# A change to a kernel

A Trainium2 kernel in raw Bass for eight cores. Each change is traced through the code before it is run; then its result is given, and at the end why.

## The inputs

The reference program's inputs, by name, type and shape, before any split over the cores:

~~~text
L0_attn_tokens: float32 [16, 2048, 1024]
L0_attn_norm_w: float32 [1024]
L0_attn_W_in: float32 [256, 1024]
L0_attn_b_in: float32 [256]
L0_attn_W_out: float32 [1024, 256]
L0_attn_b_out: float32 [1024]
L0_attn_W_skip: float32 [1024, 1024]
L0_attn_b_skip: float32 [1024]
L0_attn_log_decay: float32 [256]
L0_ffn_w1: float32 [4096, 1024]
L0_ffn_conv_w: float32 [4096, 1, 3]
L0_ffn_conv_b: float32 [4096]
L0_ffn_w2: float32 [1024, 4096]
L1_attn_wq: float32 [1024, 1024]
L1_attn_wk: float32 [1024, 1024]
L1_attn_wv: float32 [1024, 1024]
L1_attn_wo: float32 [1024, 1024]
L1_ffn_U1: float32 [1024, 256]
L1_ffn_V1: float32 [256, 4096]
L1_ffn_b1: float32 [4096]
L1_ffn_U2: float32 [4096, 256]
L1_ffn_V2: float32 [256, 1024]
L1_ffn_b2: float32 [1024]
~~~

## The kernel

This version passes the check below. Parts that the changes do not touch are left out, as marked.

~~~python
import contextlib
import numpy as np
import concourse.bass as bass
import concourse.mybir as mybir
from concourse.bass_utils import run_bass_kernel_spmd
F32 = mybir.dt.float32
BF16 = mybir.dt.bfloat16
F16 = mybir.dt.float16
FP8 = mybir.dt.float8e4
I16 = mybir.dt.int16
AF = mybir.ActivationFunctionType
ALU = mybir.AluOpType
AX = mybir.AxisListType
NCORE = 8
B, S, D = 16, 2048, 1024
BPC = B // NCORE
TOK = BPC * S
NT = TOK // 128
NW = TOK // 512
MAGIC = 1536.0
BIG = 1.0e30
XR = 12
XT = 14
class Own:
    def __init__(self, sem):
        self.sem, self.n = sem, 0
    def step(self):
        self.n += 1
        return self.sem, 1
    def last(self):
        return self.sem, self.n
class Signals:
    def __init__(self, nc, stk):
        def sem(name):
            return stk.enter_context(nc.semaphore(name))
        def sems(name, n):
            return [sem("%s%d" % (name, i)) for i in range(n)]
        self.own_v, self.own_g = sem("own_v"), sem("own_g")
        self.con_v, self.con_s, self.con_g = sem("con_v"), sem("con_s"), sem("con_g")
        self.ld_const, self.ld_win, self.ld_wout = sem("ld_const"), sem("ld_win"), sem("ld_wout")
        self.ld_wsk = sems("ld_wsk", 2)
        self.ld_low, self.ld_up, self.ld_rank = sem("ld_low"), sem("ld_up"), sem("ld_rank")
        self.ld_conv, self.ld_edge, self.ld_mask = sem("ld_conv"), sem("ld_edge"), sem("ld_mask")
        self.xio = sems("xio", XT)
        self.tile_io = sems("tile_io", 8)
        self.w_load = sems("w_load", 8)
        self.v_out, self.c_out = sems("v_out", 2), sems("c_out", 2)
        self.v_in = sems("v_in", 6)
        self.w_read, self.w_done = sem("w_read"), sem("w_done")
        self.w_acc, self.w_tot, self.w_mean = sem("w_acc"), sem("w_tot"), sem("w_mean")
        self.x_aggr, self.x_small, self.x_norm = sem("x_aggr"), sem("x_small"), sem("x_norm")
        self.x_turn, self.x_take = sem("x_turn"), sem("x_take")
        self.y_mm, self.y_pre, self.y_ln = sem("y_mm"), sem("y_pre"), sem("y_ln")
        self.y_small, self.y_scaled, self.y_done = sem("y_small"), sem("y_scaled"), sem("y_done")
        self.a_up, self.a_u, self.a_scan = sem("a_up"), sem("a_u"), sem("a_scan")
        self.a_sb, self.a_skip = sem("a_sb"), sem("a_skip")
        self.q_mean, self.q_cen, self.q_max = sem("q_mean"), sem("q_cen"), sem("q_max")
        self.q_scale, self.q_z, self.q_int = sem("q_scale"), sem("q_z"), sem("q_int")
        self.q_turn, self.q_take = sem("q_turn"), sem("q_take")
        self.c_up, self.c_mid, self.c_tap = sem("c_up"), sem("c_mid"), sem("c_tap")
        self.c_silu, self.c_edge, self.c_ext = sem("c_silu"), sem("c_edge"), sem("c_ext")
        self.c_fold, self.c_maxT, self.c_qmax = sem("c_fold"), sem("c_maxT"), sem("c_qmax")
        self.c_rep, self.c_s2, self.c_qs = sem("c_rep"), sem("c_s2"), sem("c_qs")
        self.c_u, self.c_r, self.c_int = sem("c_u"), sem("c_r"), sem("c_int")
        self.c_down, self.c_pst, self.c_pv = sem("c_down"), sem("c_pst"), sem("c_pv")
        self.c_tl, self.c_res = sem("c_tl"), sem("c_res")
        self.e_v, self.e_g, self.e_s, self.e_p = sem("e_v"), sem("e_g"), sem("e_s"), sem("e_p")
# ... lines 68 to 75 left out
        self.o_pm, self.o_tl, self.o_x3 = sem("o_pm"), sem("o_tl"), sem("o_x3")
        self.f_p, self.f_pT, self.f_h = sem("f_p"), sem("f_pT"), sem("f_h")
        self.f_hs, self.f_q, self.f_qv, self.f_qs = sem("f_hs"), sem("f_q"), sem("f_qv"), sem("f_qs")
class Dram:
    def __init__(self, nc):
# ... lines 81 to 102 left out
        self.v1 = ext("f_v1d", [256, 4096])
        self.u2 = ext("f_u2d", [4096, 256])
        self.v2 = ext("f_v2d", [256, 1024])
# ... lines 106 to 109 left out
class Memory:
# ... lines 111 to 121 left out
    def common(self, stk):
        def sb(name, shape, dt):
            return stk.enter_context(self.nc.sbuf_tensor(name, shape, dt))
        self.ident = sb("ident", [128, 128], BF16)
        self.identf = sb("identf", [128, 128], F32)
        self.idh = sb("idh", [128, 128], F16)
# ... lines 128 to 167 left out
        def sb(name, shape, dt):
            return stk.enter_context(self.nc.sbuf_tensor(name, shape, dt))
# ... lines 170 to 204 left out
    def ffn(self, stk):
        def sb(name, shape, dt):
            return stk.enter_context(self.nc.sbuf_tensor(name, shape, dt))
# ... lines 208 to 210 left out
        self.czt = sb("c_zt", [128, 1024], F16)
# ... lines 212 to 219 left out
        ur = sb("c_ur", [128, 2, 4, 128], F16)
# ... lines 221 to 227 left out
        self.ve = sb("c_ve", [48, 9], F32)
# ... lines 229 to 235 left out
        self.xe = self.cxr[1][0:48]
        self.ze = self.uf[0][0:48].rearrange("p c t -> p (c t)").bitcast(F16)
# ... lines 238 to 246 left out
    def attention(self, stk):
        def sb(name, shape, dt):
            return stk.enter_context(self.nc.sbuf_tensor(name, shape, dt))
# ... lines 250 to 262 left out
        self.bzt = [sb("b_zt%d" % i, [128, 1024], F16) for i in range(2)]
        self.vg += [sb("b_vg%d" % i, [128, 16, 65], BF16) for i in range(3, 6)]
        self.pr.append(sb("b_pr1", [128, 4, 128], BF16))
# ... lines 266 to 270 left out
        self.pr += [sb("b_pr%d" % i, [128, 4, 128], BF16) for i in range(2, 6)]
        self.cx = [sb("b_cx%d" % i, [128, 16, 64], F32) for i in range(2)]
        self.prT = [sb("b_prT%d" % i, [128, 8, 128], BF16) for i in range(2)]
        self.psPP = ps("b_psPP", [128, 1024], F32)
        self.psP = [self.psPP[:, 512 * i:512 * (i + 1)] for i in range(2)]
        bank = ps("b_psX", [128, 512], F32)
        self.psP.append(ps("b_psP2", [128, 512], F32)[:])
        self.hpsT = self.psP[2].bitcast(BF16).rearrange("p (c t) -> p c t", c=8)
        self.psS = [ps("b_psS%d" % i, [128, 4, 128], F32) for i in range(2)]
        self.bpsT = ps("b_psT", [128, 8, 128], BF16)
        psA = ps("b_psA", [128, 512], F32)
        self.bpsX = bank[:].bitcast(F16).rearrange("p (c t) -> p c t", c=8)
        self.psA = [b[:, 0:260].rearrange("p (j d) -> p j d", j=4) for b in (psA, bank)]
    def tail(self, stk):
        def sb(name, shape, dt):
            return stk.enter_context(self.nc.sbuf_tensor(name, shape, dt))
        def ps(name, shape, dt):
            return stk.enter_context(self.nc.psum_tensor(name, shape, dt))
        self.u1 = sb("f_u1", [128, 8, 256], BF16)
        self.v1 = sb("f_v1", [128, 2, 4096], BF16)
        self.u2 = self.spare[:, 0:16384].bitcast(BF16).rearrange("p (c n) -> p c n", n=256)
# ... lines 292 to 314 stand in the diff
        self.fpsT = ps("f_psT", [128, 8, 128], BF16)
def x_loaded(n):
    return 32 * (n // XR) + 16
def x_stored(n):
    return 32 * (n // XR) + 32
def fx_base(slot):
    return 32 * len(range(slot, NT, XR)) if slot < XR else 0
def fx_loaded(n):
    return fx_base(n % XT) + 32 * (n // XT) + 16
def fx_stored(n):
    return fx_base(n % XT) + 32 * (n // XT) + 32
def r_loaded(n):
    return 32 * (n // 2) + 16
def r_stored(n):
    return 32 * (n // 2) + 32
def c_loaded(n):
    base = (128, 128, 128, 128, 512, 512, 64, 64)[n % 8]
    return base + 16 * (n // 8) + 16
class Pieces:
    def __init__(self, steps, slots, lag, loads, reads, rounds):
        self.steps, self.slots, self.lag = steps, slots, lag
# ... lines 336 to 364 left out
def load_piece(E, m, s, p, ring, src, j, first=()):
# ... lines 366 to 368 left out
        for sem, value in first:
            E.wait_ge(sem, value)
    elif p.steps[old][0] == "sum":
# ... lines 372 to 374 left out
    E.dma_start(out=ring[j % p.slots], in_=src[w][n]).then_inc(s.w_load[j % p.slots], 16)
# ... lines 376 to 383 left out
        E.activation(integers(st), st, AF.Identity, scale=rs[:, w:w + 1])._wait_ge(
            s.w_mean, mean[w]).then_inc(s.w_read, 1)
# ... lines 386 to 393 left out
def mean_sums(E, s, p, acc, n, no, w):
    E.reduce_sum(acc[:, 32:33], acc[:, 0:n], axis=AX.X)._wait_ge(
# ... lines 396 to 408 left out
def scan_sync(E, m, s, d):
# ... lines 410 to 412 left out
    def fetch(n):
        if n >= XR:
            E.wait_ge(s.xio[n % XR], x_stored(n - XR))
        E.dma_start(out=m.axs[n % XR][:], in_=x_t[n]).then_inc(s.xio[n % XR], 16)
    for n in range(4):
        fetch(n)
    E.dma_start(out=m.st_in[:], in_=d.w_in_t.rearrange("(c p) n -> p c n", p=128)).then_inc(
        s.ld_win, 16)
    for j in range(2):
        E.dma_start(out=m.st_sk[:, 4 * j:4 * j + 4, :], in_=wsk_r[:, 4 * j:4 * j + 4, :]).then_inc(
            s.ld_wsk[j], 16)
    E.dma_start(out=m.st_out[:], in_=d.w_out_t.rearrange("(c p) e -> p c e", p=128)).then_inc(
        s.ld_wout, 16)
    for n in range(4, 12):
        fetch(n)
    E.dma_start(out=m.cw[:], in_=d.conv_w[:]).then_inc(s.ld_conv, 16)
    E.dma_start(out=m.cb[:], in_=d.conv_b[:]).then_inc(s.ld_conv, 16)
    for n in range(NT + 4):
        if n >= 4 and n + 8 < NT:
            fetch(n + 8)
# ... lines 433 to 453 left out
        E.dma_start(out=dst, in_=src).then_inc(s.ld_const, 16)
# ... lines 455 to 478 left out
        E.dma_start(out=y_t[n], in_=m.axs[n % XR][:]).then_inc(s.xio[n % XR], 16)
# ... lines 480 to 710 left out
def measure_vector(E, m, s, own, i, k):
# ... lines 712 to 723 left out
    if i in (3, 5, 7, 9):
        t = (i - 3) // 2
        n = 4 * k + t
        E.reduce_max(sm[:, 0, t:t + 1], m.cxs[n % 4][:], axis=AX.X,
                     apply_absolute_value=True)._wait_ge(s.q_cen, n + 1).then_inc(s.q_max, 1)
def measure_gpsimd(E, m, s, own, i, k):
# ... lines 730 to 732 left out
        n = 4 * k + t
        x = m.cxs[n % 4]
        E.tensor_scalar(x[:], x[:], -1.0, mv[:, t, 0:1], ALU.mult, ALU.add)._wait_ge(
            s.q_mean, n + 1).then_inc(s.q_cen, 1)
    if i == 11:
        am, ve, rs, a, a7, rc, iv, _ = (sm[:, j, :] for j in range(8))
        if k >= 2:
            E.wait_ge(s.q_int, 4 * (k - 2) + 4)
        E.tensor_scalar(ve, mv[:, :, 1], 1e-5, None, ALU.add)._wait_ge(
            s.q_max, 4 * k + 4).then_inc(*own.step())
        E.tensor_tensor(rs, ve, m.expo[:, 0, :], ALU.pow)._wait_ge(*own.last()).then_inc(*own.step())
        E.tensor_tensor(a, am, rs, ALU.mult)._wait_ge(*own.last()).then_inc(*own.step())
        E.tensor_scalar(a7, a, 1e-5, 1.0 / 127.0, ALU.max, ALU.mult)._wait_ge(
            *own.last()).then_inc(*own.step())
        E.tensor_tensor(rc, a7, m.expo[:, 1, :], ALU.pow)._wait_ge(*own.last()).then_inc(*own.step())
        E.tensor_tensor(iv, rc, rs, ALU.mult)._wait_ge(*own.last()).then_inc(*own.step())
        E.tensor_scalar(iv, iv, -1.0, None, ALU.mult)._wait_ge(*own.last()).then_inc(s.q_scale, 1)
SLOTS = [(k, i) for k in range(NW + 2) for i in range(32)]
ROUNDING = {}
for _n in range(32):
    ROUNDING.setdefault(4 + _n // 2 if _n < 8 else _n, []).append(_n)
# ... lines 754 to 763 stand in the diff
    return (k, i - 1) if i else (k - 1, 31)
def ended(k, i, d):
    g = 32 * k + i - d - 47
    return g // 8 if g >= 0 and g % 8 == 0 and g // 8 < NT else None
def down_piece(k, i):
    g = 32 * (k - 1) + i - 8
    return g if 0 <= g < 32 * NW else None
def w2_places(k, i):
    if k or i == 13 or i > 29:
        return []
    first = 2 * i - (0 if i < 13 else 2)
    return [first, first + 1]
def sum_places(k, i):
    if k != NW - 1 or i < 4:
        return []
    first = (i - 4) + len([j for j in range(4, i) if j % 6 == 0])
    return [first, first + 1] if i % 6 == 0 else [first]
def round_place(k, i):
    c = 32 * (k - NW) + i - 3
    return c if 0 <= c <= 32 else None
def quant_times(i, first):
# ... lines 785 to 788 left out
    hi = t0 + 512 if w % 4 == 3 else t0 + 513
    return t0, lo, hi, 6 * w + (1 if w % 4 == 0 else 0)
def t_sources(d):
    return [[d.wq[nm][128 * c:128 * (c + 1), :] for c in range(8)] for nm in "qkvo"]
def ffn_sync(E, m, s, d):
    x_t, y_t = tiles(d.x1), tiles(d.x2)
    w_src, t_src = w_sources(d), t_sources(d)
    def fetch(n):
        E.wait_ge(s.q_z, n - 3)
        E.dma_start(out=m.cxs[n % 4][:], in_=x_t[n]).then_inc(s.tile_io[n % 4], 16)
    def fetch_residual(n):
        if n >= 2:
            E.wait_ge(s.tile_io[4 + n % 2], r_stored(n - 2))
        elif n:
            E.wait_ge(s.e_p, 1)
        E.dma_start(out=m.cxr[n % 2][:], in_=x_t[n]).then_inc(s.tile_io[4 + n % 2], 16)
    for n in range(24, NT):
        E.wait_ge(s.xio[n % XR], x_stored(n))
        if n >= 26:
            load_piece(E, m, s, W_FFN, m.w2_ring, w_src, n - 26)
# ... lines 809 to 814 stand in the diff
        E.dma_start(out=m.xe[r0:6 * w + 3, :], in_=d.x1[lo:t0 + 2, :]).then_inc(s.ld_edge, 16)
# ... lines 816 to 823 stand in the diff
                if c < 2:
                    E.wait_ge(s.y_mm, NT)
                load_piece(E, m, s, W_FFN, m.w2_ring, w_src, c + 6)
        t = ended(k, i, 3)
        if t is not None:
            E.wait_ge(s.c_res, t + 1)
            E.dma_start(out=y_t[t], in_=m.cxr[t % 2][:]).then_inc(s.tile_io[4 + t % 2], 16)
            if t + 2 < NT:
                fetch_residual(t + 2)
        if (k, i) == (NW - 1, 0):
            for j in range(6):
                first = [(s.q_z, NT - 3 + j)] if j < 4 else [(s.c_up, 32 * (NW - 1))]
                load_piece(E, m, s, W_SUM, m.t_ring, t_src, j, first)
        for c in sum_places(k, i):
            if c and c + 5 < 32:
                load_piece(E, m, s, W_SUM, m.t_ring, t_src, c + 5)
        if (k, i) == (NW, 0):
            for j in range(8):
                first = ([(s.w_read, W_SUM.read((30, 31, 26, 27, 28, 29)[j]))] if j < 6
                         else [(s.c_up, 32 * NW)])
                load_piece(E, m, s, W_RND, m.t_ring, t_src, j, first)
# ... lines 845 to 847 left out
        if k + 1 < NW and quant_times(i, 13) is not None:
            n = 4 * (k + 1) + quant_times(i, 13)
            if n + 4 < NT:
                fetch(n + 4)
# ... lines 852 to 858 left out
            fetch_residual(1)
def attn_fetch(E, m, s, d, k):
    x_t = d.x2.rearrange("(k s p) d -> k p s d", p=128, s=4)
    if k >= 2:
        E.wait_ge(s.q_z, NT + 4 * (k - 2) + 4)
    E.dma_start(out=m.bxs[k % 2], in_=x_t[k]).then_inc(s.tile_io[6 + k % 2], 16)
def ffn_scalar(E, m, s):
    def quantise(n):
        E.wait_ge(s.q_scale, n // 4 + 1)
        if n:
            E.wait_ge(s.q_int, n)
        E.activation(m.czt[:], m.cxs[n % 4][:], AF.Identity, bias=m.cmagic[:],
                     scale=m.csm[n // 4 % 2][:, 6, n % 4:n % 4 + 1]).then_inc(s.q_z, 1)
    E.wait_ge(s.ld_conv, 32)
    for n in range(4):
        quantise(n)
    for k, i in SLOTS:
        g = 32 * k + i
        if k < NW:
            E.activation(m.cv[i % 4][:], m.psH[i % 2][:], AF.Identity,
                         scale=m.cw[:, 1, i:i + 1])._wait_ge(s.c_up, g + 1).then_inc(s.c_mid, 1)
# ... lines 880 to 887 stand in the diff
            read_piece(E, m, s, W_FFN, m.w2_ring, m.w2_scr, m.f_acc, m.f_rs, F_MEAN, c)
        if 0 < g <= 32 * NW:
            silu(E, m, s, *before(k, i))
        for gl in rounded(*before(k, i)):
            if gl >= 2:
                E.wait_ge(s.c_int, gl - 1)
            E.activation(m.ur[gl % 2], m.uf[gl % 4][:], AF.Identity, bias=m.cmagic[:])._wait_ge(
                s.c_u, gl + 1).then_inc(s.c_r, 1)
        t = ended(k, i, 2)
        if t is not None:
            v = m.cpv[t % 2]
            if t:
                E.wait_ge(s.c_res, t)
            E.activation(m.ctl[:], m.psO[t % 2][:], AF.Identity, bias=v[:, 4:5],
                         scale=v[:, 3:4])._wait_ge(s.c_pv, t + 1).then_inc(s.c_tl, 1)
        for c in sum_places(k, i):
            if c < 32:
                if c < 2:
                    E.wait_ge(*((s.q_int, NT), (s.q_turn, NT))[c])
                read_piece(E, m, s, W_SUM, m.t_ring, m.t_scr, m.t_acc, m.t_rs, T_MEAN, c)
        c = round_place(k, i)
# ... lines 909 to 916 left out
                E.wait_ge(s.c_u, 32 * (k - 1))
            E.copy(m.s2rep[:], m.psR[:])._wait_ge(s.c_rep, k).then_inc(s.c_s2, 1)
def silu(E, m, s, k, i):
    if k >= 2:
        E.wait_ge(s.c_down, 32 * (k - 2) + 25 + i // 4)
    elif k:
        E.wait_ge(s.w_done, 64)
    elif i == 0:
        E.wait_ge(s.a_skip, NT)
        E.wait_ge(s.a_scan, 2 * NW)
    E.activation(m.h2[k % 2][:, i, 1:511], m.cv[i % 4][:, 1:511], AF.Silu, bias=m.cb[:, i:i + 1],
                 scale=m.f_mwc[:, 0:1])._wait_ge(s.c_tap, 32 * k + i + 1).then_inc(s.c_silu, 1)
def ffn_vector(E, m, s, own):
    def quantise(n):
        if n:
            E.wait_ge(s.q_turn, n)
        E.tensor_scalar(m.cxq[:], m.czt[:], -MAGIC, m.csm[n // 4 % 2][:, 4, n % 4:n % 4 + 1],
                        ALU.add, ALU.mult)._wait_ge(s.q_z, n + 1).then_inc(s.q_int, 1)
    def take(n):
        k, t = n // 4, n % 4
        if k >= 2:
# ... lines 938 to 944 stand in the diff
            E.bn_stats(m.ste[:, i, :], m.xe[:, 512 * i:512 * (i + 1)]).then_inc(*own.step())
# ... lines 946 to 953 stand in the diff
        E.tensor_copy(m.qeT[:], m.psX[:, :, 0:48])._wait_ge(s.e_p, 1).then_inc(s.e_v, 1)
    def edge_conv(j):
        bank = m.psO[j // 2][:, 512 * (j % 2):512 * (j % 2) + 384]
        if j >= 2:
            E.wait_ge(s.e_s, j)
        E.tensor_tensor(m.he, bank.rearrange("p (c e k) -> p c e k", c=8, k=3),
                        m.cw[:, :, 8 * j:8 * j + 8].rearrange("p k c -> p c k").unsqueeze(2)
                        .broadcast_to([128, 8, 16, 3]), ALU.mult)._wait_ge(
            s.e_p, 2 + j).then_inc(s.e_v, 1)
        E.reduce_sum(m.hs[j % 2], m.he, axis=AX.X)._wait_ge(s.e_v, 5 + 2 * j).then_inc(*own.step())
        E.scalar_tensor_tensor(m.hs[j % 2], m.hs[j % 2], m.f_mwc[:, 0:1],
                               m.cb[:, 8 * j:8 * j + 8].unsqueeze(2).broadcast_to([128, 8, 16]),
                               ALU.mult, ALU.add)._wait_ge(*own.last()).then_inc(s.e_v, 1)
    def taps(k, i):
        h, a = m.psH[i % 2], m.cv[i % 4]
        E.scalar_tensor_tensor(a[:, 1:511], h[:, 0:510], m.cw[:, 0, i:i + 1], a[:, 1:511],
                               ALU.mult, ALU.add)._wait_ge(s.c_mid, 32 * k + i + 1).then_inc(*own.step())
        E.scalar_tensor_tensor(a[:, 1:511], h[:, 2:512], m.cw[:, 2, i:i + 1], a[:, 1:511],
                               ALU.mult, ALU.add)._wait_ge(*own.last()).then_inc(s.c_tap, 1)
    def extremes(k, g):
# ... lines 974 to 988 left out
    def token_max(k):
# ... lines 990 to 992 left out
        E.reduce_max(q[:, 0, :], m.psX[:, 0:4, :], axis=AX.X)._wait_ge(
            s.c_maxT, k + 1).then_inc(*own.step())
        E.tensor_scalar(q[:, 1, :], q[:, 0, :], 1e-5, 1.0 / 127.0, ALU.max, ALU.mult)._wait_ge(
            *own.last()).then_inc(*own.step())
        E.reciprocal(q[:, 2, :], q[:, 1, :])._wait_ge(*own.last()).then_inc(s.c_qmax, 1)
    def settle(gl):
        k, n = gl // 32, gl % 32
        t, c = n // 8, 4 * (n % 8)
        E.tensor_scalar(m.h2[k % 2][:, c:c + 4, 128 * t:128 * (t + 1)], m.ur[gl % 2], -MAGIC, None,
                        ALU.add)._wait_ge(s.c_r, gl + 1).then_inc(s.c_int, 1)
    def tile_stats(n):
        o, v, bs = m.psO[n % 2], m.cpv[n % 2], m.cbst[2 + n % 2]
        if n >= 2:
            E.wait_ge(s.c_pst, n - 1)
        E.bn_stats(bs[:, 0, :], o[:, 0:512])._wait_ge(s.c_down, 8 * n + 8)
        E.bn_stats(bs[:, 1, :], o[:, 512:1024]).then_inc(*own.step())
        E.bn_aggr(v[:, 0:2], bs[:])._wait_ge(*own.last()).then_inc(s.c_pst, 1)
    def t_settle(c):
        settle_piece(E, m, s, W_RND, m.t_ring,
                     lambda w, n: m.tern["qkvo"[w]][:, n, :], c)
    for n in range(4):
        quantise(n)
        take(n)
# ... lines 1016 to 1032 stand in the diff
            settle_piece(E, m, s, W_FFN, m.w2_ring, lambda w, n: m.w2[:, n, :], c)
        t = ended(k, i, 1)
        if t is not None:
            tile_stats(t)
        for gl in rounded(*before(k, i)):
            settle(gl)
        if 0 < k < NW and i % 2 == 1 and i >= 3:
            extremes(k, i // 2 - 1)
        if k == 0:
            for g in EXT_AT.get(i, ()):
                extremes(0, g)
        if i == 0 and 1 <= k <= NW:
            extremes(k - 1, 15)
            fold(k - 1)
        if (k, i) == (NW, 0):
            for w in range(4):
                mean_sums(E, s, W_SUM, m.t_acc[w], 8, 3 + w, w)
                mean_close(E, s, own, m.psH[w % 2], m.t_mwc[:, w:w + 1], m.t_rs[:, w:w + 1], 8, 3 + w)
            E.tensor_scalar(m.cqk[:], m.t_mwc[:, 0:1], m.t_mwc[:, 1:2], 0.125, ALU.mult,
                            ALU.mult)._wait_ge(s.w_mean, 6).then_inc(s.w_mean, 1)
        c = round_place(k, i)
# ... lines 1054 to 1065 left out
        if (k, i) == (1, 20):
            E.memset(m.sel, 1.0)._wait_ge(s.e_p, 5)
            E.reduce_sum(m.og, m.identf[:].rearrange("p (a g) -> p g a", g=16), axis=AX.X).then_inc(
# ... lines 1069 to 1080 left out
def ffn_tensor(E, m, s):
    def turn(n):
        if n == 4:
            E.wait_ge(s.e_v, 4)
        elif n % 4 == 0 and n:
            E.wait_ge(s.c_qmax, n // 4 - 1)
        elif n:
# ... lines 1088 to 1102 left out
    def edge_turn():
        E.wait_ge(s.q_take, 4)
        E.wait_ge(s.e_v, 3)
# ... lines 1106 to 1108 left out
    def edge_up(h):
        bank = m.psO[h // 16][:, 512 * (h // 8 % 2):512 * (h // 8 % 2) + 384].rearrange(
            "p (c e) -> p c e", c=8)
        E.wait_ge(s.e_v, 4)
# ... lines 1113 to 1117 left out
    def down(gl):
# ... lines 1119 to 1121 left out
        if g == 0:
            if tile >= 2:
                E.wait_ge(s.c_tl, tile - 1)
            else:
                E.wait_ge(s.e_v, 7 + 4 * tile)
# ... lines 1127 to 1182 left out
def ffn_gpsimd(E, m, s, own):
    def edge_scales():
        ve = m.ve
        E.tensor_scalar(ve[:, 3:4], ve[:, 1:2], 1e-5, None, ALU.add)._wait_ge(
            s.e_v, 2).then_inc(*own.step())
        E.tensor_tensor(ve[:, 4:5], ve[:, 3:4], m.expo[0:48, 0, 0:1], ALU.pow)._wait_ge(
            *own.last()).then_inc(*own.step())
        E.tensor_tensor(ve[:, 5:6], ve[:, 2:3], ve[:, 4:5], ALU.mult)._wait_ge(
            *own.last()).then_inc(*own.step())
        E.tensor_scalar(ve[:, 6:7], ve[:, 5:6], 1e-5, 1.0 / 127.0, ALU.max, ALU.mult)._wait_ge(
            *own.last()).then_inc(*own.step())
        E.tensor_tensor(ve[:, 7:8], ve[:, 6:7], m.expo[0:48, 1, 0:1], ALU.pow)._wait_ge(
            *own.last()).then_inc(*own.step())
        E.tensor_tensor(ve[:, 8:9], ve[:, 7:8], ve[:, 4:5], ALU.mult)._wait_ge(
            *own.last()).then_inc(s.e_g, 1)
    def edges(k, c):
        if k >= 2:
            E.wait_ge(s.c_down, 32 * (k - 2) + 25 + c // 4)
        elif k:
# ... lines 1202 to 1238 left out
    for k, i in SLOTS:
        if (k, i) == (0, 6):
            edge_scales()
        if k == 0:
            for c in EDGE_AT.get(i, ()):
# ... lines 1244 to 1273 left out
def quant_vector(E, m, s, own, k, i):
# ... lines 1275 to 1284 left out
    if i in (3, 4, 5, 7):
        t = min(i - 3, 3)
        E.reduce_max(m.bsm[b][:, 0, t:t + 1], m.bxs[b][:, t, :], axis=AX.X,
                     apply_absolute_value=True)._wait_ge(s.q_cen, NT + 4 * k + t + 1).then_inc(s.q_max, 1)
# ... lines 1289 to 1315 left out
def bank_uses():
    uses = [("scale", 0, 0)]
    for u in USLOTS:
# ... lines 1319 to 1321 left out
        if k + 1 < NW and i == 9:
            uses.append(("scale", k + 1, 0))
    return uses
def bankx_uses():
    uses = [("turn", t) for t in range(4)]
    for u in USLOTS:
        k, i, q = u // 16, u % 16, u - 16 - 7
        if 0 <= q < NQ and in_bankx(q):
            uses.append(("weigh", q))
        if k < NW and 11 <= i < 15:
            uses.append(("turn", 4 * (k + 1) + i - 11))
# ... lines 1333 to 1345 left out
def wait_bank(E, s, use):
# ... lines 1347 to 1352 left out
    elif nm == "v":
# ... lines 1354 to 1357 left out
def wait_bankx(E, s, use):
# ... lines 1359 to 1364 left out
    elif kind == "turn":
# ... lines 1366 to 1455 left out
def head_close_small(E, m, s, own, n):
# ... lines 1457 to 1463 left out
    E.tensor_scalar(v[:, 4, n:n + 1], cl[:, n, 0:1], -1.0, v[:, 3, n:n + 1], ALU.mult, ALU.mult)._wait_ge(
        *own.last()).then_inc(s.o_pm, 1)
def head_leave(E, m, s, n):
# ... lines 1467 to 1469 left out
    E.activation(m.otl, m.psPP[:], AF.Identity, bias=v[:, 4, n:n + 1], scale=v[:, 3, n:n + 1])._wait_ge(
        s.o_pm, n + 1).then_inc(s.o_tl, 1)
# ... lines 1472 to 1512 left out
def attn_sync(E, m, s, d):
# ... lines 1514 to 1522 left out
    for u in USLOTS:
# ... lines 1524 to 1526 left out
        if 0 <= q < NQ and q % 4 == 3:
# ... lines 1528 to 1530 left out
            E.dma_start(out=ctx_v[seq][:, 128 * w:128 * (w + 1), :].rearrange(
                            "h (a g) d -> h a (g d)", g=16),
                        in_=m.cx[t % 2][:].rearrange("p g d -> p (g d)")).then_inc(s.c_out[t % 2], 16)
        if k < NW and i % 4 == 3:
            t = 4 * k + i // 4
            rows = d.v[128 * t:128 * (t + 1), :]
            E.wait_ge(s.b_vev, 8 * k + i // 2 + 1)
            E.dma_start(out=rows, in_=m.vtok[t % 2][:]).then_inc(s.v_out[t % 2], 16)
            if t >= 6:
                E.wait_ge(s.b_av, 4 * (t - 6) + 4)
            E.wait_ge(s.v_out[t % 2], 16 * (t // 2) + 16)
            E.dma_start(out=m.vg[t % 6][:, :, 0:64],
                        in_=rows.rearrange("(a g) (t d) -> t a g d", g=16, d=64)).then_inc(
                s.v_in[t % 6], 16)
        if u == 16 * (NW - 1):
            E.wait_ge(s.q_z, 2 * NT)
            for b in range(2):
                E.wait_ge(s.c_out[b], 16 * 8)
            for n in range(4):
                tail_fetch_c(E, m, s, d, n)
            for n in range(4):
                tail_fetch_x(E, m, s, d, n)
            for n in range(4, 8):
# ... lines 1554 to 1564 stand in the diff
    E.dma_start(out=m.fxs[n % XT][:], in_=tiles(d.x2)[n]).then_inc(s.xio[n % XT], 16)
def tail_fetch_c(E, m, s, d, n):
    E.dma_start(out=m.ocs[n % 8], in_=tiles(d.ctx)[n]).then_inc(s.tile_io[n % 8], 16)
def attn_scalar(E, m, s):
    def evict(nm, buf, k, i):
        h = i + 1
        if k >= 2:
            E.wait_ge(s.b_S, 16 * (k - 2) + 16)
        E.copy(buf[0:64, :, :, 8 * h:8 * (h + 1)],
               m.psP[BANK[nm, k, i] % 3][64:128, :].rearrange("p (s a g) -> p s g a", s=4, a=8))._wait_ge(
            s.b_pp, product_no(nm, k, i)).then_inc(s.b_ev_s, 1)
    def values(k, i):
        t, half = 4 * k + i // 4, i // 2 % 2
        if t >= 2:
            E.wait_ge(s.v_out[t % 2], 16 * (t // 2))
        E.activation(m.vtok[t % 2][:, 512 * half:512 * (half + 1)], m.psP[BANK["v", k, i] % 3],
                     AF.Identity, scale=m.bsm[k % 2][:, 7, t % 4:t % 4 + 1])._wait_ge(
            s.b_pp, product_no("v", k, i)).then_inc(s.b_vev, 1)
    def attend(q):
        k, t, g0 = q // 16, q % 16 // 4, 4 * (q % 4)
        col = 16 * t + g0
# ... lines 1586 to 1599 left out
    for u in USLOTS:
# ... lines 1601 to 1625 left out
        elif n is not None:
# ... lines 1627 to 1631 left out
def attn_vector(E, m, s, own):
# ... lines 1633 to 1639 left out
    def attend(q):
        k, t, g0 = q // 16, q % 16 // 4, 4 * (q % 4)
        col = 16 * t + g0
        E.reduce_max(m.mx4[q % 4][:], m.psS[q % 2][:], axis=AX.X)._wait_ge(
# ... lines 1644 to 1650 left out
    def weigh(q):
# ... lines 1652 to 1660 left out
        if t >= 2 and q % 4 == 0:
            E.wait_ge(s.c_out[t % 2], 16 * (t // 2))
# ... lines 1663 to 1707 left out
def attn_tensor(E, m, s):
# ... lines 1709 to 1751 left out
    def weigh(q):
# ... lines 1753 to 1756 left out
        elif q in PLAIN_BEFORE:
# ... lines 1758 to 1784 left out
            head_flip(E, m, s, i - 11)
        n = head(u, 7)
        if n is not None:
            head_turn(E, m, s, n)
        for half in range(2):
            n = head(u, half)
            if n is not None:
                head_multiply(E, m, s, n, half)
def attn_gpsimd(E, m, s, d, own):
    v1_r = d.v1.rearrange("(c p) f -> p c f", p=128)
    u2_r = d.u2.rearrange("(c p) n -> p c n", p=128)
    for u in USLOTS:
        k, i = u // 16, u % 16
        if k + 1 < NW:
            if i < 9:
                quant_gpsimd(E, m, s, own, k + 1, i)
            if i == 8:
                attn_group_scale(E, m, s, own, k + 1)
        if k == NW - 1 and i == 8:
            ctx_scales(E, m, s, own, 0)
        if u == 16 * NW:
# ... lines 1806 to 1816 stand in the diff
            head_small(E, m, s, own, n)
        n = head(u, 3)
        if n is not None:
            head_residual(E, m, s, n)
        n = head(u, 2)
        if n is not None:
            head_close_small(E, m, s, own, n)
        if head_measured(u) == 2 * HEAD - 1:
            ctx_scales(E, m, s, own, 1)
def ctx_maxima(E, m, s, n):
    k, t = n // 4, n % 4
    if k >= 3:
        E.wait_ge(s.o_tl, 4 * (k - 3) + 4)
    E.reduce_max(m.osm[k % 3][:, 0, t:t + 1], m.ocs[n % 8], axis=AX.X,
                 apply_absolute_value=True)._wait_ge(s.tile_io[n % 8], c_loaded(n)).then_inc(s.o_max, 1)
def ctx_squares(E, m, s, n, dump):
    k, t = n // 4, n % 4
    E.wait_ge(s.tile_io[n % 8], c_loaded(n))
    E.activation(dump, m.ocs[n % 8], AF.Square, accum_out=m.osm[k % 3][:, 1, t:t + 1])._wait_ge(
        s.o_ss, n).then_inc(s.o_ss, 1)
def ctx_scales(E, m, s, own, k):
    am, ss, r2, a, a7, rc, iv, osc, osc2 = (m.osm[k % 3][:, j, :] for j in range(9))
# ... lines 1839 to 1885 left out
def tail_bank_uses():
    uses = []
    for g in TSLOTS:
        if 0 <= g < 32 * NW:
            uses.append(("hidden", g))
# ... lines 1891 to 1896 left out
def wait_tail_bank(E, s, use):
    n = TBANK[use] - 3
    if n >= 0:
        kind, no = TBANK_AT[n]
        E.wait_ge(s.f_hs if kind == "hidden" else s.f_pT, no + 1)
# ... lines 1902 to 1904 left out
def tail_sync(E, m, s, d):
# ... lines 1906 to 1911 left out
    for g in TSLOTS:
# ... lines 1913 to 1919 left out
        for n in range(8, NT - 4):
            if 32 * (n // 4 - 1) - 38 + 5 * (n % 4) == g:
                E.wait_ge(s.o_z, n - 3)
                tail_fetch_c(E, m, s, d, n + 4)
    for n in range(NT - XT, NT):
        E.wait_ge(s.xio[n % XT], fx_stored(n))
def tail_scalar(E, m, s):
    def quantise(n):
# ... lines 1928 to 1930 left out
        E.activation(m.ozt[:], m.ocs[n % 8], AF.Identity, bias=m.cmagic[:],
                     scale=m.osm[k % 3][:, 6, t:t + 1])._wait_ge(s.o_small, k + 1).then_inc(s.o_z, 1)
    def leave(n):
        v = m.opm[n % 2]
        if n:
            E.wait_ge(s.o_x3, n)
        E.activation(m.otl, m.fpsO[:], AF.Identity, bias=v[:, 4:5], scale=v[:, 3:4])._wait_ge(
            s.o_pm, n + 1).then_inc(s.o_tl, 1)
    def norm(n):
        v = m.fpv[n % 2]
        if n >= 2:
            E.wait_ge(s.x_turn, NT + n - 1)
        E.activation(m.fxn[n % 2][:], m.fxs[n % XT][:], AF.Identity, bias=v[:, 4:5],
                     scale=v[:, 3:4])._wait_ge(s.x_small, NT + n + 1).then_inc(s.x_norm, 1)
    def hidden(g):
        if g >= 8:
            E.wait_ge(s.f_q, g - 7)
        E.activation(m.fhs[g % 8][:], m.fpsH[TBANK["hidden", g] % 3][:], AF.Gelu_apprx_tanh,
                     bias=m.b1[:, g % 32:g % 32 + 1])._wait_ge(s.f_h, g + 1).then_inc(s.f_hs, 1)
    def ranks(k):
        if k >= 2:
            E.wait_ge(s.y_mm, NT + 4 * (k - 2) + 4)
        E.copy(m.qT[k % 2][:, 1, :], m.psQ[:, 1, :])._wait_ge(s.f_q, 32 * k + 32).then_inc(s.f_qs, 1)
    def rescale(n):
        o, y = m.fpo[n % 2], m.ob[n % 2]
# ... lines 1956 to 1963 stand in the diff
                E.wait_ge(s.ld_const, 112)
            hidden(g)
        for c in ranked(g):
            if c % 32 == 31:
                ranks(c // 32)
        n = due(g, OUT + 4)
        if n is not None:
            rescale(n)
        n = begun(g, 15)
        if n is not None:
            norm(n)
        n = begun(g, 10)
        if n is not None:
            leave(n)
        n = begun(g, 0)
        if n is not None:
            quantise(n)
        n = measured(g)
        if n is not None:
            if n >= 12:
                E.wait_ge(s.o_small, n // 4 - 2)
            ctx_squares(E, m, s, n, m.osq[:])
def tail_vector(E, m, s, own):
    def settle(n):
        if n:
            E.wait_ge(s.o_turn, n)
        E.tensor_scalar(m.oxq[:], m.ozt[:], -MAGIC, None, ALU.add)._wait_ge(
# ... lines 1991 to 1995 left out
    def close(n, half):
        v, bs = m.opm[n % 2], m.fbst[4 + n % 2]
# ... lines 1998 to 2004 left out
    def stats(n):
        bs, v, x = m.fbst[n % 2], m.fpv[n % 2], m.fxs[n % XT]
# ... lines 2007 to 2010 left out
        E.bn_aggr(v[:, 0:2], bs[:])._wait_ge(*own.last()).then_inc(s.x_aggr, 1)
    def accept(n):
        k, t = n // 4, n % 4
        if k >= 2:
            E.wait_ge(s.f_p, 2 * k - 2)
        E.tensor_copy(m.fxnT[k % 2][:, :, 128 * t:128 * (t + 1)], m.fpsT[:])._wait_ge(
            s.x_turn, NT + n + 1).then_inc(s.x_take, 1)
    def low(k, i):
        if k >= 2:
            E.wait_ge(s.f_h, 32 * (k - 1))
        E.tensor_copy(m.pT[k % 2][:, i, :], m.fpsH[TBANK["low", 2 * k + i] % 3][:])._wait_ge(
            s.f_p, 2 * k + i + 1).then_inc(s.f_pT, 1)
    def ranks(k):
        if k >= 2:
            E.wait_ge(s.y_mm, NT + 4 * (k - 2) + 4)
        E.tensor_copy(m.qT[k % 2][:, 0, :], m.psQ[:, 0, :])._wait_ge(
            s.f_q, 32 * k + 32).then_inc(s.f_qv, 1)
    def add_bias(n):
        y, o, bs = m.ob[n % 2], m.fpo[n % 2], m.fbst[2 + n % 2]
        if n >= 2:
# ... lines 2031 to 2036 stand in the diff
            s.y_pre, 1)
        E.bn_stats(bs[:, 0, :], y[:, 0:512])._wait_ge(s.y_pre, NT + n + 1)
        E.bn_stats(bs[:, 1, :], y[:, 512:1024]).then_inc(*own.step())
        E.bn_aggr(o[:, 0:2], bs[:])._wait_ge(*own.last()).then_inc(s.y_ln, 1)
    attention_over(E, s)
    for g in TSLOTS:
        for c in ranked(g):
            if c % 32 == 31:
                ranks(c // 32)
        n = due(g, OUT + 1)
        if n is not None:
            add_bias(n)
        n = begun(g, 17)
        if n is not None:
            accept(n)
        n = begun(g, 13)
        if n is not None:
            stats(n)
        for half in (1, 0):
            n = begun(g, 7 + half)
# ... lines 2057 to 2069 left out
def tail_tensor(E, m, s):
    def flip(n):
        wait_turned(E, s, ("flip", n))
        E.wait_ge(s.o_int, n - HEAD + 1)
        for c in range(8):
            ins = E.transpose(m.fpsT[:, c, :], m.oxq[:, 128 * c:128 * (c + 1)], m.ident[:])
# ... lines 2076 to 2093 left out
    def low(k, i):
        if i == 0:
            E.wait_ge(s.x_take, NT + 4 * k + 4)
        wait_tail_bank(E, s, ("low", 2 * k + i))
        for c in range(8):
            ins = E.matmul(m.fpsH[TBANK["low", 2 * k + i] % 3][:], m.u1[:, c, 128 * i:128 * (i + 1)],
                           (m.fxnT[k % 2] if k else m.bxqT[1])[:, c, :], start=(c == 0), stop=(c == 7))
        ins.then_inc(s.f_p, 1)
    def hidden(g):
        k, i = g // 32, g % 32
        if i == 0:
            E.wait_ge(s.f_pT, 2 * k + 2)
        wait_tail_bank(E, s, ("hidden", g))
        for c in range(2):
            ins = E.matmul(m.fpsH[TBANK["hidden", g] % 3][:], m.v1[:, c, 128 * i:128 * (i + 1)],
                           m.pT[k % 2][:, c, :], start=(c == 0), stop=(c == 1))
        ins.then_inc(s.f_h, 1)
    def rank(g):
        k, i = g // 32, g % 32
        if g == 0:
            E.wait_ge(s.o_tl, 4)
# ... lines 2115 to 2120 stand in the diff
                           start=(i == 0), stop=(i == 31))
# ... lines 2122 to 2127 stand in the diff
        if n + 10 < NT:
            E.wait_ge(s.o_tl, n + 11)
        else:
            E.wait_ge(s.y_pre, NT + n)
        for half in range(2):
            for c in range(2):
                ins = E.matmul(m.fpsO[:, 512 * half:512 * (half + 1)],
                               m.qT[k % 2][:, c, 128 * t:128 * (t + 1)],
                               m.v2[:, c, 512 * half:512 * (half + 1)], start=(c == 0), stop=(c == 1))
        ins.then_inc(s.y_mm, 1)
# ... lines 2138 to 2146 stand in the diff
        n = due(g, OUT)
        if n is not None:
            outer(n)
        n = begun(g, 16)
        if n is not None:
            turn(n)
        for half in (1, 0):
            n = begun(g, 6 + half)
            if n is not None:
                multiply(n, half)
        n = begun(g, 3)
        if n is not None:
            flip(n)
        for k, i in lows(g):
            if k + i == 0:
                E.wait_ge(s.ld_low, 16)
            low(k, i)
def tail_gpsimd(E, m, s, own):
    def close(n):
        v, sm, t = m.opm[n % 2], m.osm[n // 4 % 3], n % 4
        E.tensor_scalar(v[:, 2:3], v[:, 1:2], sm[:, 8, t:t + 1], 1e-5, ALU.mult, ALU.add)._wait_ge(
# ... lines 2168 to 2172 left out
        E.tensor_scalar(v[:, 4:5], v[:, 0:1], -1.0, v[:, 3:4], ALU.mult, ALU.mult)._wait_ge(
            *own.last()).then_inc(s.o_pm, 1)
# ... lines 2175 to 2178 left out
    def small(n):
        v = m.fpv[n % 2]
# ... lines 2181 to 2186 left out
    def finish(n):
        o = m.fpo[n % 2]
# ... lines 2189 to 2229 left out
    own = Own(s.own_v)
# ... lines 2231 to 2240 left out
    own = Own(s.own_g)
# ... lines 2242 to 2307 left out
def kernel(**inputs):
# ... lines 2309 to 2313 left out
    for ci in range(NCORE):
        m = {k: g[k] for ks in _KEYS.values() for k in ks}
        m["x"] = xs[ci]
        in_maps.append(m)
    res = run_bass_kernel_spmd(nc, in_maps, core_ids=list(range(NCORE)))
    return np.concatenate([r["y"].reshape(BPC, S, D) for r in res.results],
                          axis=0).reshape(B, S, D)
~~~

## The check

Each version is built for the chip and then run in the instruction-level simulator with its race detector on. The run must end, and the outputs must be finite and agree with the reference within bounds. A version can fail by a data race, a semaphore race, a deadlock, NaN or inf, wrong values, a read of memory that it has not written, or a refusal by the build. The simulator fills memory that was never written with NaN and refuses most reads of bytes that still belong to an earlier tile.

## Change 1, to the kernel above

~~~diff
--- before.py
+++ after.py
@@ -292,23 +292,23 @@
         self.v2 = sb("f_v2", [128, 2, 1024], BF16)
         self.b1 = sb("f_b1", [128, 32], F32)
         self.b2rep = sb("f_b2rep", [128, 1024], F32)
+        self.ozt = sb("o_zt", [128, 1024], F16)
+        self.oxq = sb("o_xq", [128, 1024], BF16)
+        self.osq = sb("o_sq", [128, 1024], BF16)
+        self.fbst = [sb("f_bst%d" % i, [128, 2, 6], F32) for i in range(6)]
+        self.fpv = [sb("f_pv%d" % i, [128, 5], F32) for i in range(2)]
+        self.fpo = [sb("f_po%d" % i, [128, 5], F32) for i in range(2)]
+        self.opm = [sb("o_pm%d" % i, [128, 6], F32) for i in range(2)]
+        self.pT = [sb("f_pT%d" % i, [128, 2, 512], BF16) for i in range(2)]
         self.fxs = self.cxs + [sb("f_xs%d" % i, [128, 1024], F32) for i in range(4, XT)]
         self.fxn = [sb("f_xn%d" % i, [128, 1024], BF16) for i in range(2)]
         self.fxnT = [sb("f_xnT%d" % i, [128, 8, 512], BF16) for i in range(2)]
-        self.pT = [sb("f_pT%d" % i, [128, 2, 512], BF16) for i in range(2)]
         self.fhs = [sb("f_hs%d" % i, [128, 512], BF16) for i in range(8)]
         self.qT = [sb("f_qT%d" % i, [128, 2, 512], BF16) for i in range(2)]
         self.ob = [sb("f_ob%d" % i, [128, 1024], F32) for i in range(2)]
-        self.fbst = [sb("f_bst%d" % i, [128, 2, 6], F32) for i in range(6)]
-        self.fpv = [sb("f_pv%d" % i, [128, 5], F32) for i in range(2)]
-        self.fpo = [sb("f_po%d" % i, [128, 5], F32) for i in range(2)]
-        self.ozt = sb("o_zt", [128, 1024], F16)
-        self.oxq = sb("o_xq", [128, 1024], BF16)
         self.cqT = [self.spare[:, 16384 + 2048 * i:16384 + 2048 * (i + 1)].bitcast(BF16).rearrange(
             "p (c m) -> p c m", c=8) for i in range(2)]
-        self.osq = sb("o_sq", [128, 1024], BF16)
         self.otl = self.spare[:, 20480:24576].bitcast(F32)
-        self.opm = [sb("o_pm%d" % i, [128, 6], F32) for i in range(2)]
         self.fpsH = [ps("f_psH%d" % i, [128, 512], F32) for i in range(3)]
         self.psQ = ps("f_psQ", [128, 2, 512], F32)
         self.fpsO = ps("f_psO", [128, 1024], F32)
@@ -754,10 +754,7 @@
 EDGE_AT = {}
 for _c in range(0, 32, 4):
     EDGE_AT.setdefault(max(_c + 1, 4 * (_c // 8) + 16), []).append(_c)
-EXT_AT = {}
-for _g in range(15):
-    _slot = max(_i for _i in EDGE_AT if 4 * (_g // 2) in EDGE_AT[_i])
-    EXT_AT.setdefault(max(2 * _g + 3, _slot + 1), []).append(_g)
+EXT_AT = {_g + 17: (_g,) for _g in range(15)}
 def rounded(k, i):
     return [32 * (k - 1) + n for n in ROUNDING.get(i, ())] if 0 <= k - 1 < NW else []
 def before(k, i):
@@ -809,6 +806,8 @@
     for n in range(20, 24):
         E.wait_ge(s.xio[n % XR], x_stored(n))
     E.wait_ge(s.y_done, NT)
+    for n in range(4):
+        fetch(n + 4)
     E.wait_ge(s.e_v, 1)
     for w in range(NW):
         t0, lo, hi, r0 = edge_rows(w)
@@ -816,8 +815,6 @@
         E.dma_start(out=m.xe[6 * w + 3:6 * w + 3 + hi - t0 - 510, :],
                     in_=d.x1[t0 + 510:hi, :]).then_inc(s.ld_edge, 16)
     fetch_residual(0)
-    for n in range(4):
-        fetch(n + 4)
     for k, i in SLOTS:
         for c in w2_places(k, i):
             if c + 6 < len(W_FFN.steps):
@@ -880,8 +877,8 @@
         if (k, i) == (0, 8):
             E.activation(m.ze, m.xe, AF.Identity, bias=m.cmagic[0:48],
                          scale=m.ve[:, 8:9])._wait_ge(s.e_g, 1).then_inc(s.e_s, 1)
-        if k == 0 and i % 4 == 2 and 14 <= i < 30:
-            j = (i - 14) // 4
+        if k == 0 and i % 4 == 3 and 15 <= i < 31:
+            j = (i - 15) // 4
             E.activation(m.edge[:, 8 * j:8 * j + 8, :], m.hs[j % 2], AF.Silu)._wait_ge(
                 s.e_v, 6 + 2 * j).then_inc(s.e_s, 1)
         for c in w2_places(k, i):
@@ -938,7 +935,7 @@
             E.wait_ge(s.c_up, 32 * (k - 1))
         E.tensor_copy(m.cxqT[k % 2][:, :, 128 * t:128 * (t + 1)], m.psX[:])._wait_ge(
             s.q_turn, n + 1).then_inc(s.q_take, 1)
-    def edge_measure():
+    def edge_centre():
         ve = m.ve
         E.wait_ge(s.ld_edge, 256)
         for i in range(2):
@@ -946,8 +943,7 @@
         E.bn_aggr(ve[:, 0:2], m.ste[:])._wait_ge(*own.last()).then_inc(*own.step())
         E.tensor_scalar(m.xe, m.xe, ve[:, 0:1], None, ALU.subtract)._wait_ge(
             *own.last()).then_inc(*own.step())
-        E.reduce_max(ve[:, 2:3], m.xe, axis=AX.X, apply_absolute_value=True)._wait_ge(
-            *own.last()).then_inc(s.e_v, 1)
+        return own.last()
     def edge_turn():
         E.tensor_scalar(m.qe, m.ze, -MAGIC, m.ve[:, 6:7], ALU.add, ALU.mult)._wait_ge(
             s.e_s, 1).then_inc(s.e_v, 1)
@@ -1016,17 +1012,20 @@
     for k, i in SLOTS:
         if (k, i) == (0, 0):
             E.memset(m.xe, 0.0)._wait_ge(s.y_done, NT).then_inc(s.e_v, 1)
-        if (k, i) == (0, 6):
-            edge_measure()
         if (k, i) == (0, 8):
             edge_turn()
-        if k == 0 and i % 4 == 2 and 14 <= i < 30:
-            edge_conv((i - 14) // 4)
         if (k, i) == (0, 13):
             mean_sums(E, s, W_FFN, m.f_acc[1], 32, 2, 1)
             mean_close(E, s, own, m.psR, m.f_mwc[:, 1:2], m.f_rs[:, 1:2], 32, 2)
         if k < NW:
             taps(k, i)
+        if (k, i) == (0, 5):
+            own_edge = edge_centre()
+        if (k, i) == (0, 6):
+            E.reduce_max(m.ve[:, 2:3], m.xe, axis=AX.X, apply_absolute_value=True)._wait_ge(
+                *own_edge).then_inc(s.e_v, 1)
+        if k == 0 and i % 4 == 2 and 14 <= i < 30:
+            edge_conv((i - 14) // 4)
         for c in w2_places(k, i):
             if c == 26:
                 E.wait_ge(s.y_mm, NT)
@@ -1554,11 +1553,11 @@
                 tail_fetch_c(E, m, s, d, n)
         if u == 16 * NW:
             E.wait_ge(s.o_z, 4)
-            for n in range(8, 12):
-                tail_fetch_c(E, m, s, d, n)
             E.wait_ge(s.b_S, 16 * (NW - 1))
             E.dma_start(out=m.b1[:], in_=d.b1[:]).then_inc(s.ld_const, 16)
             E.dma_start(out=m.b2rep[:], in_=d.b2[:].broadcast_to([128, 1024])).then_inc(s.ld_const, 16)
+        if u >= 16 * NW and u % 4 == 2 and u < 16 * (NW + 1):
+            tail_fetch_c(E, m, s, d, 8 + (u - 16 * NW) // 4)
 def tail_fetch_x(E, m, s, d, n):
     if n >= XT:
         E.wait_ge(s.xio[n % XT], fx_stored(n - XT))
@@ -1806,11 +1805,14 @@
             E.wait_ge(s.b_S, 16 * (NW - 1))
             E.wait_ge(s.b_pp, 24 * NW)
             E.dma_start(out=m.u1[:], in_=d.u1.rearrange("(c p) n -> p c n", p=128)).then_inc(s.ld_low, 16)
-            for j in range(2):
-                E.dma_start(out=m.v1[:, :, 2048 * j:2048 * (j + 1)],
-                            in_=v1_r[:, :, 2048 * j:2048 * (j + 1)]).then_inc(s.ld_up, 16)
-                E.dma_start(out=m.u2[:, 16 * j:16 * (j + 1), :],
-                            in_=u2_r[:, 16 * j:16 * (j + 1), :]).then_inc(s.ld_rank, 16)
+        j = (u - 16 * NW) // 2 - 1
+        if u % 2 == 0 and 0 <= j < 4:
+            E.dma_start(out=m.v1[:, :, 1024 * j:1024 * (j + 1)],
+                        in_=v1_r[:, :, 1024 * j:1024 * (j + 1)]).then_inc(s.ld_up, 16)
+        elif u % 2 == 0 and 4 <= j < 8:
+            E.dma_start(out=m.u2[:, 8 * (j - 4):8 * (j - 3), :],
+                        in_=u2_r[:, 8 * (j - 4):8 * (j - 3), :]).then_inc(s.ld_rank, 16)
+        elif u % 2 == 0 and j == 8:
             E.dma_start(out=m.v2[:], in_=d.v2.rearrange("(c p) f -> p c f", p=128)).then_inc(s.ld_rank, 16)
         n = head(u, 4)
         if n is not None:
@@ -1956,8 +1958,6 @@
         E.activation(y[:], y[:], AF.Identity, bias=o[:, 4:5], scale=o[:, 3:4])._wait_ge(
             s.y_small, NT + n + 1).then_inc(s.y_scaled, 1)
     attention_over(E, s)
-    for t in range(NT - 2, NT):
-        E.wait_ge(s.c_out[t % 2], 16 * (t // 2) + 16)
     for g in TSLOTS:
         if 0 <= g < 32 * NW:
             if g == 0:
@@ -2031,6 +2031,8 @@
             E.wait_ge(s.y_done, NT + n - 1)
         if n == 0:
             E.wait_ge(s.ld_const, 112)
+            for t in range(NT - 2, NT):
+                E.wait_ge(s.c_out[t % 2], 16 * (t // 2) + 16)
         E.wait_ge(s.y_mm, NT + n + 1)
         E.tensor_tensor(y[:, 0:512], m.fpsO[:, 0:512], m.b2rep[:, 0:512], ALU.add)
         E.tensor_tensor(y[:, 512:1024], m.fpsO[:, 512:1024], m.b2rep[:, 512:1024], ALU.add).then_inc(
@@ -2115,6 +2117,8 @@
         elif i == 0:
             E.wait_ge(s.f_qv, k)
             E.wait_ge(s.f_qs, k)
+        if g < 32 and g % 8 == 0:
+            E.wait_ge(s.ld_rank, 2 * g + 16)
         E.wait_ge(s.f_hs, g + 1)
         for c in range(2):
             ins = E.matmul(m.psQ[:, c, :], m.u2[:, i, 128 * c:128 * (c + 1)], m.fhs[g % 8][:],
@@ -2122,6 +2126,8 @@
         ins.then_inc(s.f_q, 1)
     def outer(n):
         k, t = n // 4, n % 4
+        if n == 0:
+            E.wait_ge(s.ld_rank, 80)
         if t == 0:
             E.wait_ge(s.f_qv, k + 1)
             E.wait_ge(s.f_qs, k + 1)
@@ -2138,9 +2144,8 @@
     attention_over(E, s)
     for g in TSLOTS:
         if 0 <= g < 32 * NW:
-            if g == 0:
-                E.wait_ge(s.ld_up, 32)
-                E.wait_ge(s.ld_rank, 48)
+            if g < 32 and g % 8 == 0:
+                E.wait_ge(s.ld_up, 2 * g + 16)
             hidden(g)
         for c in ranked(g):
             rank(c)
~~~

### Trace

1. Hunks in order.
 - Memory.tail: `ozt`, `oxq`, `osq`, `fbst`, `fpv`, `fpo`, `opm`, `pT` are allocated before `fxs`, so `fxs` to `ob` move up.
 - `EXT_AT`: becomes `{g+17: (g,)}`.
 - ffn_sync: four `fetch(n + 4)` move ahead of the `e_v` wait and the `xe` loads.
 - ffn_scalar: the edge Silu moves from slots 14, 18, 22, 26 to 15, 19, 23, 27.
 - ffn_vector: `edge_measure` is split into `edge_centre` at (0,5) and a `reduce_max` at (0,6); `edge_conv` follows `taps`.
 - attn_sync: `tail_fetch_c` 8..11 is spread over slots.
 - attn_gpsimd: `v1` comes in four DMAs and `u2` in four, with `v2` last, on `ld_up` and `ld_rank`.
 - tail_scalar loses its `c_out` waits; `add_bias(0)` gains them.
 - tail_tensor: staged waits on `ld_rank` and `ld_up` replace the total waits.

2. Memory.tail. The moved group takes 3*2048 + 288 + 40 + 40 + 48 + 4096 bytes, about 10.6 KB. The same tiles are allocated, so the total is unchanged apart from padding. With the 28800 bytes of `u1`, `v1`, `v2`, `b1` and `b2rep` ahead, `fhs` moves from offset 94336 to about 100900 and `ob` from 106624 to about 113200, where it is now last. Does a tile now lie on the attention's `cx` while a `c_out` DMA still reads it? The attention's offsets depend on lines 250 to 262, which are left out. The placement of the new wait suggests that only `ob` is meant to meet `cx`. This stays undecided.

3. `EXT_AT`. Are the edges written before `extremes(0, g)` in queue order? The old formula `max(_c + 1, 4*(_c//8) + 16)` puts c = 0 and 4 at slot 16, 8 and 12 at 20, 16 and 20 at 24, 24 at 28 and 28 at 29. g = 0 is at 17, g = 4 (c = 8) at 21, g = 12 (c = 24) at 29 and g = 14 (c = 28) at 31. Each slot is later than its chunk's slot, and silu of column 2g+1 = 29 is issued at slot 30. The order in g is kept, so counts on `c_ext` keep their meaning. No cycle appears.

4. ffn_sync. `fetch(4)` waits for `q_z` >= 1 and `fetch(7)` for `q_z` >= 4. Could sync now hold up the quantising that it waits for? Scalar `quantise(3)` needs `q_int` 3, and vector `quantise(2)` needs `q_turn` 2. These come from the vector prologue and from tensor, ahead of slot (0,0), and none waits on the `xe` loads. `q_z` therefore reaches 4 and the loads follow. Closed.

5. Edge chain. The memset makes `e_v` 1 and the `reduce_max` makes it 2, which `edge_scales` awaits at (0,6). `edge_centre` stops at its subtract and returns `own.last()`; the `reduce_max` waits on that pair. The taps between add own steps only, so the threshold still covers the subtract. `edge_turn` at (0,8) needs `e_s` 1, which scalar gives at its own slot 8 after `c_mid`; scalar's silu of column 7 needs only `taps(0,7)`. No cycle is found.
 For `edge_conv(j)` at slots 14, 18, 22 and 26, `e_v` goes 4, 5, 6 and so on, matching `5 + 2 * j`. Scalar's Silu j follows one slot later with `6 + 2 * j`. `edge_conv(2)` waits for `e_s` 2, which Silu 0 at slot 15 gives. Closed.

6. attn_sync. `u` = 130, 134, 138 and 142 give n = 8, 9, 10 and 11. The `o_z` >= 4 wait at u = 128 precedes them on the same queue and protects `ocs` slots 0..3. The last weigh is near u = 127 + 23 = 150, so `USLOTS` reaches these slots. The counts per `tile_io` slot are unchanged.

7. attn_gpsimd slots. `j = (u - 128) // 2 - 1`: u = 130 gives 0, u = 136 gives 3, u = 138 gives 4, u = 144 gives 7 and u = 146 gives 8. Every piece is issued once. The pieces cover 4 x 1024 = 4096 columns of `v1` and 4 x 8 = 32 rows of `u2`. For u < 128, j is negative and nothing is issued. The `b_S` and `b_pp` waits at u = 128 come first on the queue. Totals are `ld_up` 64 and `ld_rank` 80.

8. The staged waits. The producer is `.then_inc(s.ld_up, 16)` four times on one semaphore, with no wait on `ld_up` between issues. The consumer is `E.wait_ge(s.ld_up, 2 * g + 16)` for g = 0, 8, 16 and 24, that is 16, 32, 48 and 64. Does 16 mean that piece 0 has landed? The Trainium skill's DMA page says a DMA's 16 is made of single increments from engines that finish independently, and that with two DMAs in flight on one semaphore the later one's early completions can fill the earlier one's count. Piece 1 may have given 8 while piece 0 has given 8; the wait for 16 then passes and `hidden(0)` may read columns of `v1` not yet landed.

9. Does something else order the pieces? Both are issued on gpsimd two slots apart. Printed lines between them, such as the head helpers, contain no wait on `ld_up`. The DMA page also states that completion is not FIFO per issuing engine, so the shared queue does not help. `attention_over` runs before `hidden(0)`, but its lines are left out and its name concerns the attention's end; had it waited for `ld_up`, the staged waits would have no purpose. Only the last wait, 64, equals the full total. The old waits of 32 and 48 were full totals and did not have this property.

10. `ld_rank` repeats it: 16, 32, 48 and 64 are partial against a total of 80, with four `u2` pieces and `v2` in flight. Only the wait for 80 in `outer(0)` is complete. By contrast, `ld_wsk` gives each half its own semaphore, and `w_load`, `xio` and `tile_io` give each slot one.

11. Moved `c_out` waits. Scalar's quantising no longer follows them, so `o_z` may no longer carry that order to `tail_fetch_c(16)`, which reads the second sequence's ctx. Whether tail_sync waits for itself is in lines 1906 to 1911, left out. For `ob`, `add_bias(0)` waits for both semaphores in full before writing. This is a possible DRAM race, undecided.

12. Weighing. The edge and `EXT_AT` moves close. The layout and ctx order stay open as lesser risks. The partial waits on `ld_up` and `ld_rank` can be met by increments of different unordered DMAs whatever the timing, and a race detector should report that at the first one. The forecast is a semaphore race.

Verdict before the run: it fails with a semaphore race (chance of passing: 6 in 100).

### Result

The version failed with a semaphore race.

~~~text
SemaphoreRace: PE (I-20961) waits for semaphore $111 ld_up >= 16, which can be met by Pool (I-25322) (incremented it to 16) and also by Pool (I-25338) (incremented it to 64): on hardware the wait may pass after either.
~~~

## Trying a fix

Step 8 found this fault: PE's `ld_up >= 16` belongs to `hidden(0)`, and the named Pool increments to 16 and 64 come from different `v1` pieces. Step 10's `ld_rank` shares it. Pool must see each piece landed before issuing the next; this needs no new semaphore.

~~~diff
--- before.py
+++ after.py
@@ -1808,10 +1808,15 @@
         j = (u - 16 * NW) // 2 - 1
         if u % 2 == 0 and 0 <= j < 4:
+            if j:
+                E.wait_ge(s.ld_up, 16 * j)
             E.dma_start(out=m.v1[:, :, 1024 * j:1024 * (j + 1)],
                         in_=v1_r[:, :, 1024 * j:1024 * (j + 1)]).then_inc(s.ld_up, 16)
         elif u % 2 == 0 and 4 <= j < 8:
+            if j > 4:
+                E.wait_ge(s.ld_rank, 16 * (j - 4))
             E.dma_start(out=m.u2[:, 8 * (j - 4):8 * (j - 3), :],
                         in_=u2_r[:, 8 * (j - 4):8 * (j - 3), :]).then_inc(s.ld_rank, 16)
         elif u % 2 == 0 and j == 8:
+            E.wait_ge(s.ld_rank, 64)
             E.dma_start(out=m.v2[:], in_=d.v2.rearrange("(c p) f -> p c f", p=128)).then_inc(s.ld_rank, 16)
         n = head(u, 4)
~~~

Every uncounted increment now follows the increments that a partial wait counted, for `ld_up` at 16, 32 and 48 and for `ld_rank` at 16 to 64. Totals stay 64 and 80. Each new Pool wait needs only DMAs already issued, so it adds no cycle. The moved `c_out` waits and the tail layout rest on lines left out and may hide a second race. A pass is more likely than not. Chance of passing: 77 in 100.

The patched version passed the check.

The pass confirms the cause. The patch cures it on both semaphores but adds more order than needed: Pool waits seven times and no two pieces of one semaphore are in flight together, an overlap given up. "Pool must see each piece landed before issuing the next" is too strong, since one semaphore per piece would also do. The `ld_rank` waits were not tested alone, and the patched version was not run on a chip.

## Why change 1 failed

The rule that decides the case: a wait for part of a total is sound when each increment it did not count is ordered after the wait, or after the increments it counted. The Trainium skill's DMA page adds that one semaphore is needed per in-flight slot. Before the change, tensor waited at g = 0 for the full totals, 32 and 48, so every piece had landed.

A run on a chip could give wrong values: the page reports stale reads observed on trn2, in one test program, with a semaphore shared by DMAs in flight. This kernel on a chip is not run.

The trace in hindsight. Step 8 decided it, with step 9 ruling out queue order. Step 10's same pattern on `ld_rank` was not reported, and the patched version orders those pieces as well. Step 7's slots and totals hold when recounted. Step 3 calls `max(_c + 1, 4*(_c//8) + 16)` the old formula, but it is the one for `EDGE_AT`, which the change keeps; the slots it derives are right.

Steps 2 and 11 rested on left-out lines. The patched version leaves the layout and the moved `c_out` waits as they were, so the check found no fault there. Step 9 inferred from purpose what `attention_over` does; the message shows that it does not order the pieces.

To carry over. When several increments share one semaphore and a consumer waits for part of the total, check that each increment the wait does not count is ordered after the wait, or after the increments that it counts.
